# Two conditioned transformer blocks: rotary attention, gated MLP, latent-compressed attention

A Trainium2 kernel in Tile, and a series of changes to it. Each change is traced through the code, then its result is given.

The kernel keeps 32 sequences of 64 tokens as eight units `x_units[u]` of 256 columns with the features on the partitions, and sends each unit through `attention0`, `mlp` (two units per call) and `attention1`. Each of these is a Python generator that emits a piece of instructions and yields a cost and a latency; `Order.run` picks the next piece by rank and by `done / total`, which fixes the order in which the code is emitted. TensorE does the projections, scores, transposes and column means into PSUM banks of the tags `at`, `gu` and `acc`, while VectorE, ScalarE and GpSimd do the normalisation, rotation and softmax in SBUF. The working tiles share rings of few slots per tag; a slot is granted at a tile's first write, in code order within the tag, once an earlier tile's last access is done. The last two units run with buffers that `own` carves out of the weight, `h2` and `act` rings, and the results leave by DMA on the SP queue.

## The inputs

The reference program's inputs, by name, type and shape:

~~~text
x: float32 [32, 64, 512]
pos_BxS: int32 [32, 64]
cond_2048: float32 [32, 512]
L0_cond_ln1_w: float32 [512]
L0_cond_ln1_tw: float32 [512, 512]
L0_cond_ln2_w: float32 [512]
L0_cond_ln2_tw: float32 [512, 512]
L0_cond_Wq: float32 [512, 512]
L0_cond_Wk: float32 [64, 512]
L0_cond_Wv: float32 [64, 512]
L0_cond_Wo: float32 [512, 512]
L0_cond_Wg: float32 [2048, 512]
L0_cond_Wu: float32 [2048, 512]
L0_cond_Wd: float32 [512, 2048]
L1_cond_W_ada: float32 [1024, 512]
L1_cond_b_ada: float32 [1024]
L1_cond_Wq: float32 [512, 512]
L1_cond_Wkd: float32 [128, 512]
L1_cond_Wku: float32 [128, 128]
L1_cond_Wvu: float32 [128, 128]
L1_cond_Wo: float32 [512, 512]
~~~

## The kernel

This version passes the check below.

~~~python
from contextlib import ExitStack
import numpy as np
import concourse.bass as bass
import concourse.tile as tile
from concourse import mybir
from concourse._compat import with_exitstack
from concourse.masks import make_identity
F32 = mybir.dt.float32
I32 = mybir.dt.int32
AF = mybir.ActivationFunctionType
ALU = mybir.AluOpType
AX = mybir.AxisListType
PSUM = bass.MemoryType.PSUM
P = 128
B, S, D = 32, 64, 512
T = B * S
KC = D // P
UT = 256
US = UT // S
NU = T // UT
GT = 512
NG = T // GT
FF = 2048
NF = FF // P
HD0, HALF0 = 64, 32
HD1, HALF1 = 32, 16
NKV1 = 4
LAT = 128
EPS0, EPS1 = 1e-6, 1e-5
INV_FREQ0 = (
    1.0, 0.7498942, 0.56234133, 0.4216965, 0.31622776, 0.23713736,
    0.17782794, 0.13335215, 0.1, 0.074989416, 0.05623413, 0.04216965,
    0.03162278, 0.023713736, 0.017782794, 0.013335215, 0.01, 0.0074989423,
    0.0056234132, 0.004216965, 0.0031622779, 0.0023713738, 0.0017782794, 0.0013335214,
    0.001, 0.0007498942, 0.0005623413, 0.0004216965, 0.0003162278, 0.00023713738,
    0.00017782794, 0.00013335215,
)
TURN = (0.15911865234375, 3.628432750701904e-05, 6.4192136051133275e-09, 1.4247115856860781e-12)
ROUND = 12582912.0
TWO_PI = float(np.nextafter(np.float32(2 * np.pi), np.float32(0)))
C_COND, C_VECS, C_CS1, C_MASK, C_FREQ = 0, KC * B, KC * B + 16, KC * B + 16 + 2 * S, KC * B + 20 + 2 * S
C_ALL = C_FREQ + 1
class Job:
    def __init__(self, pieces, total=1.0, rank=0):
        self.pieces, self.total, self.rank = pieces, total, rank
        self.done, self.ready = 0.0, 0.0
class Order:
    def __init__(self):
        self.now = 0.0
    def run(self, jobs, until=(), width=99):
        waiting = [j for j in jobs if j.rank > 0]
        live = [j for j in jobs if j.rank <= 0]
        while True:
            while waiting and sum(j.rank > 0 for j in live) < width:
                live.append(waiting.pop(0))
            if not live or (until and not any(j in live + waiting for j in until)):
                return live + waiting
            able = [j for j in live if j.ready <= self.now] or [min(live, key=lambda j: j.ready)]
            job = min(able, key=lambda j: (max(j.rank, 0), j.done / j.total))
            self.now = max(self.now, job.ready)
            got = next(job.pieces, None)
            if got is None:
                live.remove(job)
                continue
            cost, latency = got
            self.now += cost
            job.done += cost
            job.ready = self.now + latency
@with_exitstack
def two_blocks(ctx: ExitStack, tc: tile.TileContext, a: dict, out: bass.AP):
    nc = tc.nc
    const = ctx.enter_context(tc.tile_pool(name="const", bufs=1))
    wk = ctx.enter_context(tc.tile_pool(name="wk", bufs=2))
    psum = ctx.enter_context(tc.tile_pool(name="psum", bufs=2, space=PSUM))
    BANKS = {"at": 2, "gu": 2, "acc": 4}
    def bank(tag, name):
        return psum.tile([P, 512], F32, tag=tag, name=name, bufs=BANKS[tag])
    homes = {"now": ("at",), "n": 0}
    def abank(name):
        tags = homes["now"]
        homes["n"] += 1
        return bank(tags[homes["n"] % len(tags)], name)
    def fixed(tag, shape, dtype=F32):
        return const.tile(shape, dtype, tag=tag, name=tag)
    def work(tag, shape, name, bufs=2):
        return wk.tile(shape, F32, tag=tag, name=name, bufs=bufs)
    ident = fixed("ident", [P, P])
    make_identity(nc, ident)
    ones = fixed("ones", [P, P])
    nc.gpsimd.memset(ones, 1.0 / D)
    spread = fixed("spread", [P, US, P])
    nc.gpsimd.memset(spread, 0.0)
    for q in range(US):
        rows = slice(q * HALF0, (q + 1) * HALF0)
        block = ident[rows, rows].unsqueeze(1).to_broadcast([HALF0, 4, HALF0])
        nc.gpsimd.tensor_copy(spread[rows, q].rearrange("p (q f) -> p q f", f=HALF0), block)
    sign_of = fixed("sign_of", [P, 1])
    nc.vector.memset(sign_of[:64], 1.0)
    nc.vector.memset(sign_of[64:], -1.0)
    eps0 = fixed("eps0", [P, 1])
    nc.gpsimd.memset(eps0, EPS0)
    eps1 = fixed("eps1", [P, 1])
    nc.gpsimd.memset(eps1, EPS1)
    small = fixed("small", [P, C_ALL])
    nc.sync.dma_start(small, a["small"])
    condT = small[:, C_COND:C_VECS].rearrange("p (k b) -> p k b", b=B)
    vecs = small[:, C_VECS:C_CS1]
    cs1 = small[:, C_CS1:C_MASK].rearrange("p (w s) -> p w s", s=S)
    kmask = small[:, C_MASK:C_FREQ]
    freq = small[:, C_FREQ:C_ALL]
    kblk0 = [fixed(f"kblk0{i}", [P, US, 2, S]) for i in range(2)]
    vblk0 = [fixed(f"vblk0{i}", [P, US, 2, S]) for i in range(2)]
    vblk1 = [fixed(f"vblk1{i}", [P, US, 2, 2 * HD1]) for i in range(2)]
    s0a = fixed("s0a", [P, KC, B])
    s0b = fixed("s0b", [P, KC, B])
    s1 = fixed("s1", [P, KC, B])
    t1 = fixed("t1", [P, KC, B])
    angle = fixed("angle", [P, 2, NU * S])
    wqkv = fixed("wqkv", [P, KC, 640])
    wo0 = fixed("wo0", [P, KC, D])
    wq1 = fixed("wq1", [P, KC, D])
    wkd = fixed("wkd", [P, KC, LAT])
    wkv1 = fixed("wkv1", [P, 2, P])
    wo1 = fixed("wo1", [P, KC, D])
    x_units = {}
    XB = NU - 1
    def load_x(u):
        xt = work("x", [P, KC, UT], f"x_{u}", XB)
        nc.sync.dma_start(xt, a["x"][u])
        x_units[u] = xt
    MW = 4
    chunks = {}
    def load_chunks(upto):
        for j in range(len(chunks), min(upto, NG * NF)):
            t = work("mw", [P, 3, 512], f"mw_{j}", MW)
            nc.sync.dma_start(t, a["wmlp"][j % NF])
            chunks[j] = t
    mods = []
    def load_mod(i):
        if i < 2:
            t = work("h2", [P, KC, D], f"mod_{i}", 2)
            nc.sync.dma_start(t, a["mod"][i])
            mods.append([t[:, :, c * P : (c + 1) * P] for c in range(KC)])
            return
        mods.append([])
        for j in range(2):
            t = work("mw", [P, KC, D // 2], f"mod_{i}_{j}", MW)
            nc.sync.dma_start(t, a["mod"][i][:, :, j * 256 : (j + 1) * 256])
            mods[i] += [t[:, :, c * P : (c + 1) * P] for c in range(2)]
    load_mod(0)
    load_x(0)
    posi = work("pT", [P, GT], "posi", 3).bitcast(I32)
    nc.sync.dma_start(posi, a["pos"])
    nc.sync.dma_start(wqkv, a["wqkv"])
    load_x(1)
    load_mod(1)
    nc.sync.dma_start(wo0, a["wo0"])
    load_mod(2)
    load_mod(3)
    load_x(2)
    load_x(3)
    def modulation(i):
        dst = (s0a, s0b, s1, t1)[i]
        ps = abank(f"ps_mod{i}")
        for k in range(KC):
            for c in range(KC):
                nc.tensor.matmul(
                    ps[c * B : (c + 1) * B, :P],
                    condT[:, k, :],
                    mods[i][c][:, k, :],
                    start=(k == 0),
                    stop=(k == KC - 1),
                )
        rows = work("latT", [P, UT], f"rows_{i}", 1)[:, :P]
        nc.vector.tensor_copy(rows, ps[:, :P])
        yield 1.2, 0.5
        pt = abank(f"pt_mod{i}")
        nc.tensor.transpose(pt[:, :P], rows, ident)
        got = pt[:, :P].rearrange("p (c b) -> p c b", b=B)
        v = vecs[:, KC * i : KC * (i + 1)].unsqueeze(2).to_broadcast([P, KC, B])
        if i < 2:
            nc.vector.scalar_tensor_tensor(dst, got, 1.0, v, ALU.add, ALU.mult)
        elif i == 2:
            nc.vector.scalar_tensor_tensor(dst, got, 1.0, v, ALU.add, ALU.add)
        else:
            nc.vector.tensor_tensor(dst, got, v, ALU.add)
        yield 0.1, 0.0
    def angles(u0, u1):
        cols = slice(u0 * S, u1 * S)
        def room(tag, name, bufs):
            return work(tag, [P, 512], f"{name}_{u0}", bufs)[:, : (u1 - u0) * S]
        posf, sign = room("u", "posf", 2), room("v", "sign", 2)
        ang, lo, hi, prod = (room("p", n, 4) for n in ("ang", "lo", "hi", "prod"))
        acc, rnd = angle[:, 0, cols], angle[:, 1, cols]
        nc.vector.tensor_copy(posf, posi[:, cols])
        nc.vector.tensor_scalar(sign, posf, 0.0, None, ALU.is_ge)
        nc.vector.tensor_scalar(sign, sign, 2.0, -1.0, ALU.mult, ALU.add)
        nc.vector.tensor_tensor(posf, posf, sign, ALU.mult)
        nc.vector.tensor_scalar(ang, posf, freq, None, ALU.mult)
        nc.vector.scalar_tensor_tensor(lo, ang, 4097.0, ang, ALU.mult, ALU.subtract)
        nc.vector.scalar_tensor_tensor(hi, ang, 4097.0, lo, ALU.mult, ALU.subtract)
        nc.vector.tensor_tensor(lo, ang, hi, ALU.subtract)
        def fraction(dst, src):
            nc.vector.tensor_scalar(rnd, src, ROUND, ROUND, ALU.add, ALU.subtract)
            nc.vector.tensor_tensor(dst, src, rnd, ALU.subtract)
        first = True
        for piece, turn in ((hi, 0), (hi, 1), (lo, 0), (hi, 2), (lo, 1)):
            nc.vector.tensor_scalar(prod, piece, TURN[turn], None, ALU.mult)
            if first:
                fraction(acc, prod)
                first = False
            else:
                fraction(prod, prod)
                nc.vector.tensor_tensor(acc, acc, prod, ALU.add)
        nc.vector.scalar_tensor_tensor(acc, lo, TURN[2], acc, ALU.mult, ALU.add)
        nc.vector.scalar_tensor_tensor(acc, ang, TURN[3], acc, ALU.mult, ALU.add)
        fraction(prod, acc)
        nc.vector.tensor_scalar(lo, prod, 0.25, None, ALU.add)
        fraction(hi, lo)
        nc.scalar.activation(acc, hi, AF.Sin, scale=TWO_PI)
        nc.scalar.activation(rnd, prod, AF.Sin, scale=TWO_PI)
        nc.vector.tensor_tensor(rnd, rnd, sign, ALU.mult)
    def tables(u, r):
        ps = abank(f"tab_{u}").rearrange("p (i b s) -> p i b s", i=2, s=S)
        for b in range(US):
            nc.tensor.matmul(
                ps[:, :, b], spread[:, b], angle[:, :, u * S : (u + 1) * S], start=True, stop=True
            )
        cs = work("cs", [P, 2, UT], f"cs_{u}", 2)
        cos, sin = cs[:, 0], cs[:, 1]
        ps = ps.rearrange("p i b s -> p i (b s)")
        nc.vector.tensor_tensor(cos, ps[:, 0], r, ALU.mult)
        nc.vector.scalar_tensor_tensor(sin, ps[:, 1], sign_of, r, ALU.mult, ALU.mult)
        return cos, sin
    def per_seq(s, u):
        return s[:, :, US * u : US * (u + 1)].unsqueeze(3).to_broadcast([P, KC, US, S])
    def by_seq(ap):
        return ap.rearrange("p c (b s) -> p c b s", s=S)
    def all_chunks(row):
        return row.unsqueeze(1).to_broadcast([P, KC, UT])
    RING = {"h": 4, "p": 4, "pT": 3, "sq": 1, "latT": 1, "kr": 1}
    def space(room, tag, columns, name):
        if room is not None and tag in room:
            return room[tag].pop(0)[:, :columns]
        return work(tag, [P, columns], f"{name}", RING.get(tag, 2))
    def mean_of(t, lean, name):
        if lean:
            ps = abank(name)
            for k in range(KC):
                nc.tensor.matmul(ps[:, :UT], ones, t[:, k], start=(k == 0), stop=(k == KC - 1))
        else:
            nc.gpsimd.tensor_tensor(t[:, 0:2], t[:, 0:2], t[:, 2:4], ALU.add)
            nc.gpsimd.tensor_tensor(t[:, 0], t[:, 0], t[:, 1], ALU.add)
            yield 0.0, 3.5
            ps = abank(name)
            nc.tensor.matmul(ps[:, :UT], ones, t[:, 0], start=True, stop=True)
        return ps[:, :UT]
    def inverse_root(mean, eps, r):
        nc.scalar.activation(r, mean, AF.Sqrt, bias=eps)
        nc.vector.reciprocal(r, r)
    def rms(u, s, h, lean, name):
        x = x_units[u]
        sq = work("h" if lean else "sq", [P, KC, UT], f"sq_{name}", 4 if lean else 1)
        nc.scalar.activation(sq, x, AF.Square)
        if lean:
            c = KC // 2
            for e, part in ((nc.vector, slice(0, c)), (nc.gpsimd, slice(c, KC))):
                to = h[:, part].rearrange("p c (b s) -> p c b s", s=S)
                of = x[:, part].rearrange("p c (b s) -> p c b s", s=S)
                by = s[:, part, US * u : US * (u + 1)].unsqueeze(3).to_broadcast([P, c, US, S])
                e.tensor_tensor(to, of, by, ALU.mult)
            yield 0.0, 1.5
        else:
            nc.gpsimd.tensor_tensor(by_seq(h), by_seq(x), per_seq(s, u), ALU.mult)
        ps = yield from mean_of(sq, lean, f"ms_{name}")
        r = work("r", [P, UT], f"r_{name}", 2)
        inverse_root(ps, eps0, r)
        return r
    def project(ps, w, cols, h):
        for k in range(KC):
            nc.tensor.matmul(ps, w[:, k, cols], h[:, k, :], start=(k == 0), stop=(k == KC - 1))
    def rotate(dst, src, cos, sin, shape, name, room=None):
        rows = dst.shape[0]
        half = rows // 2
        lo, hi = slice(0, half), slice(half, rows)
        u, v = (space(room, tag, 512, f"{tag}_{name}") for tag in "uv")
        def cut(t, r):
            t = t[r, : shape[1] * shape[2]]
            return t.rearrange("p (c t) -> p c t", t=shape[2])
        every = slice(0, rows)
        nc.vector.tensor_tensor(cut(u, every), src[every], cos, ALU.mult)
        nc.vector.tensor_tensor(cut(v, lo), src[hi], sin[hi], ALU.mult)
        nc.vector.tensor_tensor(cut(v, hi), src[lo], sin[lo], ALU.mult)
        nc.gpsimd.tensor_tensor(dst, cut(u, every), cut(v, every), ALU.add)
    def softmax(sc, scale, name, p):
        heads = [P, 8, S]
        s3 = sc.rearrange("p (h k) -> p h k", k=S)
        mx = work("mx", [P, 8], f"mx_{name}", 3)
        nc.vector.tensor_reduce(mx, s3, AX.X, ALU.max)
        p3 = p.rearrange("p (h k) -> p h k", k=S)
        nc.vector.tensor_tensor(p3, s3, mx.unsqueeze(2).to_broadcast(heads), ALU.subtract)
        nc.scalar.activation(p, p, AF.Exp, scale=scale)
        sm = work("sm", [P, 8], f"sm_{name}", 3)
        nc.vector.tensor_reduce(sm, p3, AX.X, ALU.add)
        nc.vector.reciprocal(sm, sm)
        nc.gpsimd.tensor_tensor(p3, p3, sm.unsqueeze(2).to_broadcast(heads), ALU.mult)
        return p
    def turned(p, name, pT):
        pp = abank(f"pp_{name}").rearrange("p (c t) -> p c t", c=KC)
        for c in range(KC):
            nc.tensor.transpose(pp[:, c, :], p[:, c * P : (c + 1) * P], ident)
        nc.scalar.copy(pT, pp.rearrange("p c t -> p (c t)"))
        return pT
    def output(u, cT, w, name, last=False):
        x = x_units[u]
        for h in range(2):
            po = abank(f"po_{name}_{h}").rearrange("p (c t) -> p c t", c=2)
            for c in range(2):
                o = 2 * h + c
                project(po[:, c], w, slice(o * P, (o + 1) * P), cT)
            part = slice(2 * h, 2 * h + 2)
            nc.vector.tensor_tensor(x[:, part], x[:, part], po, ALU.add)
            if last:
                nc.sync.dma_start(out[u][:, part], x[:, part])
            yield 3.4, 0.0
    h2s = {}
    def attention0(u, lean=False, early=None):
        g = u // 2
        half = slice((u % 2) * UT, (u % 2 + 1) * UT)
        kb, vb = kblk0[u % 2], vblk0[u % 2]
        h = work("h", [P, KC, UT], f"h0_{u}", 4)
        norm = rms(u, s0a, h, lean, f"a{u}")
        yield next(norm)
        if early:
            early()
        r = yield from norm
        cos, sin = tables(u, r)
        yield 1.0, 0.0
        qT = work("qT", [P, KC, UT], f"qT0_{u}", 2)
        def query(i):
            q = abank(f"q0_{u}_{i}").rearrange("p (c t) -> p c t", c=2)
            for c in range(2):
                project(q[:, c], wqkv, slice((2 * i + c) * P, (2 * i + c + 1) * P), h)
            two = [P, 2, UT]
            rotate(
                qT[:, 2 * i : 2 * i + 2],
                q,
                cos.unsqueeze(1).to_broadcast(two),
                sin.unsqueeze(1).to_broadcast(two),
                two,
                f"q0_{u}_{i}",
            )
        query(0)
        yield 3.4, 0.0
        kv = abank(f"kv0_{u}")
        project(kv[:, :UT], wqkv, slice(D, D + P), h)
        ku = work("u", [P, 512], f"ku_{u}")[:HD0, :UT]
        kw = work("v", [P, 512], f"kw_{u}")[:HD0, :UT]
        a_, b_ = slice(0, HALF0), slice(HALF0, HD0)
        nc.vector.tensor_tensor(ku, kv[:HD0, :UT], cos[:HD0], ALU.mult)
        nc.vector.tensor_tensor(kw[a_], kv[b_, :UT], sin[HD0 : HD0 + HALF0], ALU.mult)
        nc.vector.tensor_tensor(kw[b_], kv[a_, :UT], sin[a_], ALU.mult)
        vT = work("vT", [P, US, 2, S], f"vT_{u}", 1)
        twice = [HD0, US, 2, S]
        nc.vector.tensor_tensor(
            vT[HD0:],
            kv[HD0:, :UT].rearrange("p (b s) -> p b s", s=S).unsqueeze(2).to_broadcast(twice),
            r[HD0:].rearrange("p (b s) -> p b s", s=S).unsqueeze(2).to_broadcast(twice),
            ALU.mult,
        )
        for i, part in enumerate((a_, b_)):
            for hh in range(2):
                to = slice((2 * i + hh) * HALF0, (2 * i + hh + 1) * HALF0)
                ins = [t[part].rearrange("p (b s) -> p b s", s=S) for t in (ku, kw)]
                nc.vector.tensor_tensor(kb[to, :, hh, :], *ins, ALU.add)
        yield 1.7, 0.0
        query(1)
        yield 3.4, 0.0
        vt = abank(f"vt_{u}").rearrange("p (b d) -> p b d", d=P)
        for b in range(US):
            nc.tensor.transpose(vt[:, b, :HD0], vT[HD0:, b].rearrange("p r s -> p (r s)"), ident[HD0:, HD0:])
        for i in range(2):
            rows = slice(i * S, (i + 1) * S)
            nc.scalar.copy(vb[rows, :, i, :], vt[rows, :, :HD0])
        yield 0.3, 4.5
        ps = []
        for t in range(2):
            sc = abank(f"sc0_{u}_{t}")
            for c in range(KC):
                for b in range(2):
                    rows = slice(b * S, (b + 1) * S)
                    cols = slice((2 * t + b) * S, (2 * t + b + 1) * S)
                    nc.tensor.matmul(
                        sc[rows, c * P : (c + 1) * P],
                        qT[:, c, cols],
                        kb[:, 2 * t + b].rearrange("p h k -> p (h k)"),
                        start=True,
                        stop=True,
                    )
            ps.append(softmax(sc, HD0**-0.5, f"0_{u}_{t}", space(None, "p", 512, f"p0_{u}_{t}")))
            yield 1.0, 5.0 * t
        cT = work("h", [P, KC, UT], f"cT0_{u}", 4)
        for t in range(2):
            pT = turned(ps[t], f"0_{u}_{t}", space(None, "pT", 512, f"pT0_{u}_{t}")).rearrange("p (c t) -> p c t", c=KC)
            yield 0.5, 1.2
            cx = abank(f"cx0_{u}_{t}").rearrange("p (b c s) -> p b c s", b=2, c=KC)
            for b in range(2):
                nc.tensor.matmul(
                    cx[:, b],
                    vb[:, 2 * t + b].rearrange("p r d -> p (r d)"),
                    pT[:, :, b * S : (b + 1) * S],
                    start=True,
                    stop=True,
                )
            to = cT[:, :, t * P : (t + 1) * P].rearrange("p c (b s) -> p b c s", s=S)
            for b in range(2):
                nc.scalar.copy(to[:, b], cx[:, b])
            yield 0.9, 1.5 * t
        yield from output(u, cT, wo0, f"0_{u}")
        if u % 2 == 0:
            h2s[g] = work("h2", [P, KC, GT], f"h2_{g}", 2)
        h = h2s[g][:, :, half]
        r = yield from rms(u, s0b, h, lean, f"b{u}")
        nc.vector.tensor_tensor(h, h, all_chunks(r), ALU.mult)
        yield 0.43, 0.0
    def attention1(u, room=None):
        vb = room["vb"] if room else vblk1[u % 2]
        x = x_units[u]
        lean = room is not None and "h" in room
        def tile4(tag, name):
            return space(room, tag, KC * UT, name).rearrange("p (c t) -> p c t", t=UT)
        h = tile4("h", f"h1_{u}")
        if lean:
            mean = yield from mean_of(x, True, f"mean_{u}")
        else:
            sums = tile4("sq", f"sum_{u}")
            nc.gpsimd.tensor_tensor(sums[:, 0:2], x[:, 0:2], x[:, 2:4], ALU.add)
            nc.gpsimd.tensor_tensor(sums[:, 0], sums[:, 0], sums[:, 1], ALU.add)
            yield 0.0, 3.5
            mean = abank(f"mean_{u}")[:, :UT]
            nc.tensor.matmul(mean, ones, sums[:, 0], start=True, stop=True)
        nc.vector.tensor_tensor(h, x, all_chunks(mean), ALU.subtract)
        sq = tile4("sq", f"sq1_{u}")
        nc.scalar.activation(sq, h, AF.Square)
        nc.gpsimd.tensor_tensor(by_seq(h), by_seq(h), per_seq(s1, u), ALU.mult)
        yield 0.43, 3.0
        var = yield from mean_of(sq, lean, f"var_{u}")
        r = space(room, "r", UT, f"r_c{u}")
        inverse_root(var, eps1, r)
        nc.vector.tensor_tensor(h, h, all_chunks(r), ALU.mult)
        nc.gpsimd.tensor_tensor(by_seq(h), by_seq(h), per_seq(t1, u), ALU.add)
        yield 0.43, 5.5
        lat = abank(f"lat_{u}")
        project(lat[:, :UT], wkd, slice(0, LAT), h)
        latT = space(room, "latT", UT, f"latT_{u}")
        nc.scalar.copy(latT, lat[:, :UT])
        yield 1.7, 0.0
        qT = tile4("qT", f"qT1_{u}")
        cos, sin = cs1[:, 0, :], cs1[:, 1, :]
        def query(i):
            q = abank(f"q1_{u}_{i}")
            for c in range(2):
                project(q[:, c * UT : (c + 1) * UT], wq1, slice((2 * i + c) * P, (2 * i + c + 1) * P), h)
            many = [P, 2 * US, S]
            rotate(
                qT[:, 2 * i : 2 * i + 2].rearrange("p c (b s) -> p (c b) s", s=S),
                q.rearrange("p (c s) -> p c s", s=S),
                cos.unsqueeze(1).to_broadcast(many),
                sin.unsqueeze(1).to_broadcast(many),
                many,
                f"q1_{u}_{i}",
                room,
            )
        query(0)
        yield 3.4, 0.0
        kv = abank(f"kv1_{u}")
        nc.tensor.matmul(kv[:, :UT], wkv1[:, 0], latT, start=True, stop=True)
        for t in range(2):
            nc.tensor.matmul(
                kv[:, UT + t * P : UT + (t + 1) * P], latT[:, t * P : (t + 1) * P], wkv1[:, 1], start=True, stop=True
            )
        kr = space(room, "kr", UT, f"kr_{u}").rearrange("p (b s) -> p b s", s=S)
        few = [P, US, S]
        rotate(
            kr,
            kv[:, :UT].rearrange("p (b s) -> p b s", s=S),
            cos.unsqueeze(1).to_broadcast(few),
            sin.unsqueeze(1).to_broadcast(few),
            few,
            f"k1_{u}",
            room,
        )
        kb = space(room, "kb1", KC * UT, f"kb1_{u}").rearrange("p (b g s) -> p b g s", b=US, g=NKV1)
        wide = [P, US, NKV1, S]
        mask = kmask.unsqueeze(1).unsqueeze(3).to_broadcast(wide)
        nc.gpsimd.tensor_tensor(kb, kr.unsqueeze(2).to_broadcast(wide), mask, ALU.mult)
        for t in range(2):
            for b in range(2):
                v = kv[b * S : (b + 1) * S, UT + t * P : UT + (t + 1) * P]
                v = v.rearrange("p (m r d) -> p m r d", m=2, r=2)
                for r in range(2):
                    nc.scalar.copy(
                        vb[r * S : (r + 1) * S, 2 * t + b, :, r * HD1 : (r + 1) * HD1], v[:, :, r, :]
                    )
        yield 0.9, 0.0
        query(1)
        yield 3.4, 4.5
        cT = tile4("h", f"cT1_{u}")
        def scores(t, h_):
            sc = abank(f"sc1_{u}_{t}_{h_}")
            for j in range(2):
                for b in range(2):
                    cols = slice((2 * t + b) * S, (2 * t + b + 1) * S)
                    nc.tensor.matmul(
                        sc[b * S : (b + 1) * S, j * 256 : (j + 1) * 256],
                        qT[:, 2 * h_ + j, cols],
                        kb[:, 2 * t + b].rearrange("p g k -> p (g k)"),
                        start=True,
                        stop=True,
                    )
            name = f"1_{u}_{t}_{h_}"
            return softmax(sc, HD1**-0.5, name, space(room, "p", 512, f"p{name}"))
        def context(t, ps):
            pTs = []
            for h_ in range(2):
                name = f"1_{u}_{t}_{h_}"
                pT = turned(ps[h_], name, space(room, "pT", 512, f"pT{name}"))
                pTs.append(pT.rearrange("p (j m t) -> p j m t", j=2, m=2))
                yield 0.5, 1.2 * h_
            cx = abank(f"cx1_{u}_{t}").rearrange("p (b c s) -> p b c s", b=2, c=KC)
            for h_ in range(2):
                for b in range(2):
                    for m in range(2):
                        nc.tensor.matmul(
                            cx[m * S : (m + 1) * S, b, 2 * h_ : 2 * h_ + 2, :],
                            vb[:, 2 * t + b, m, :],
                            pTs[h_][:, :, m, b * S : (b + 1) * S],
                            start=True,
                            stop=True,
                        )
            to = cT[:, :, t * P : (t + 1) * P].rearrange("p c (b s) -> p b c s", s=S)
            for b in range(2):
                nc.scalar.copy(to[:, b], cx[:, b])
            yield 1.0, 1.5 * t
        ps = []
        for t in range(2):
            for h_ in range(2):
                ps.append(scores(t, h_))
                yield 1.0, 0.0 if lean and not t else 5.0 * h_
            if not lean:
                yield from context(t, ps[-2:])
        if lean:
            yield from context(0, ps[:2])
            yield from context(1, ps[2:])
        yield from output(u, cT, wo1, f"1_{u}", True)
    def mlp(g):
        h = h2s[g]
        accs = [bank("acc", f"down_{g}_{c}") for c in range(KC)]
        def down(f, act):
            w = chunks[g * NF + f][:, 2]
            for c in range(KC):
                nc.tensor.matmul(accs[c], w[:, c * P : (c + 1) * P], act, start=(f == 0), stop=(f == NF - 1))
            load_chunks(g * NF + f + 1 + MW)
        before = None
        for f in range(NF):
            w = chunks[g * NF + f]
            gate, up = bank("gu", f"gate_{g}_{f}"), bank("gu", f"up_{g}_{f}")
            for ps, i in ((gate, 0), (up, 1)):
                for k in range(KC):
                    nc.tensor.matmul(
                        ps, w[:, i, k * P : (k + 1) * P], h[:, k, :], start=(k == 0), stop=(k == KC - 1)
                    )
                if i == 0:
                    sg = work("sg", [P, GT], f"sg_{g}_{f}", 2)
                    nc.scalar.activation(sg, gate, AF.Silu)
                yield 3.4, 0.0
            act = work("act", [P, GT], f"act_{g}_{f}", 3)
            nc.vector.tensor_tensor(act, sg, up, ALU.mult)
            if before is not None:
                down(*before)
                yield 3.4, 0.0
            before = f, act
        down(*before)
        for i in range(2):
            x = x_units[2 * g + i]
            for c in range(KC):
                nc.vector.tensor_tensor(x[:, c], x[:, c], accs[c][:, i * UT : (i + 1) * UT], ALU.add)
        yield 3.4, 0.0
    A0, A1, M = 24.0, 24.0, 164.0
    order = Order()
    def first(u, rank=0):
        return Job(attention0(u), A0, rank)
    def second(u, rank=0):
        return Job(attention1(u), A1, rank)
    def other_mods():
        for i in range(1, 4):
            yield from modulation(i)
    def after(*jobs):
        for j in jobs:
            yield from j
    def early():
        angles(0, 2)
        for z in (kblk0[0], vblk0[0], kblk0[1], vblk0[1], *vblk1):
            nc.gpsimd.memset(z, 0.0)
    everywhere = ("at", "gu", "acc", "acc")
    homes["now"] = everywhere
    for _ in modulation(0):
        pass
    head = [Job(attention0(u, True, early if u == 0 else None), A0, 1 + u) for u in range(2)]
    rest = order.run([*head, Job(other_mods(), 5.4, 3)], until=(head[0],))
    load_chunks(MW)
    for w, key in ((wq1, "wq1"), (wkd, "wkd"), (wkv1, "wkv1"), (wo1, "wo1")):
        nc.sync.dma_start(w, a[key])
    for u in range(4, XB):
        load_x(u)
    def pair(g):
        for u in (2 * g, 2 * g + 1):
            yield from attention0(u, early=(lambda: angles(u, u + 2)) if u % 2 == 0 else None)
    pairs = [Job(pair(g), 2 * A0, 4) for g in range(1, NG)]
    rest = order.run([*rest, pairs[0]], until=(head[1],), width=2)
    homes["now"] = ("at",)
    for g in range(NG):
        if g == 2:
            load_x(7)
        now = Job(mlp(g), M)
        jobs = [*rest, now]
        if g + 1 < NG:
            if g:
                jobs.append(pairs[g])
            pairs[g].rank = 0
        if g == 1:
            jobs.append(Job(attention1(0), A1))
        elif g == 2:
            jobs.append(Job(after(attention1(1), attention1(2)), 2 * A1))
        elif g == 3:
            chain = after(attention1(3), attention1(4), attention1(5, {"vb": vblk1[1]}))
            jobs.append(Job(chain, 2.5 * A1))
        rest = order.run(jobs, until=(now, *pairs[g : g + 1]))
    homes["now"] = everywhere
    def own(i, vb):
        big = [work("mw", [P, 1536], f"own_mw{i}_{j}", MW) for j in range(2)]
        eight = work("h2", [P, 2048], f"own_h2{i}", 2)
        sq = big[1][:, :1024]
        u, v = big[1][:, 1024:], work("act", [P, 512], f"own_v{i}", 3)
        return {
            "vb": vb,
            "h": [big[0][:, :1024], sq],
            "sq": [sq],
            "latT": [big[0][:, 1024:1280]],
            "kr": [big[0][:, 1280:]],
            "u": [u] * 3,
            "v": [v] * 3,
            "p": [eight[:, j * 512 : (j + 1) * 512] for j in range(4)],
            "pT": [u, v] * 2,
        }
    nc.gpsimd.memset(vblk0[0], 0.0)
    rooms = [own(0, vblk1[0]), own(1, vblk0[0])]
    for tag, ring, cols in (("qT", "h", 1024), ("kb1", "h", 1024), ("r", "sg", UT)):
        rooms[1][tag] = [work(ring, [P, cols], f"own_{tag}", RING.get(ring, 2))]
    order.run([*rest, *(Job(attention1(6 + i, room), A1, 1 + i) for i, room in enumerate(rooms))])
def _lay(w):
    return np.ascontiguousarray(w.T.reshape(-1, P, w.shape[0]).transpose(1, 0, 2))
def _column(v):
    return v.reshape(-1, P).T
def kernel(**inputs):
    import concourse.bacc as bacc
    from concourse.bass_utils import run_bass_kernel_spmd as run
    i = {k: np.asarray(v) for k, v in inputs.items()}
    wq0 = i["L0_cond_Wq"].reshape(4, 2, 2, HALF0, D).transpose(0, 2, 1, 3, 4).reshape(D, D)
    wq1 = i["L1_cond_Wq"].reshape(NKV1, 4, 2, HALF1, D).transpose(1, 2, 0, 3, 4).reshape(D, D)
    wku = i["L1_cond_Wku"].reshape(NKV1, 2, HALF1, LAT).transpose(1, 0, 2, 3).reshape(P, LAT)
    wo1 = i["L1_cond_Wo"].reshape(D, NKV1, 4, HD1).transpose(0, 2, 1, 3).reshape(D, D)
    f1 = 1.0 / 10000.0 ** (np.arange(0, HD1, 2) / HD1)
    e1 = f1[np.arange(P) % HALF1][:, None] * np.arange(S)[None, :]
    sign = np.where(np.arange(P) < 64, 1.0, -1.0)[:, None]
    cs1 = np.concatenate([np.cos(e1), sign * np.sin(e1)], 1).astype(np.float32)
    mask = (np.arange(P)[:, None] % 64 // HALF1 == np.arange(NKV1)).astype(np.float32)
    freq = np.tile(np.array(INV_FREQ0, np.float32), 4)[:, None]
    lay_mod = np.concatenate([_lay(i[k]) for k in ("L0_cond_ln1_tw", "L0_cond_ln2_tw", "L1_cond_W_ada")], 2)
    by_unit = i["x"].reshape(NU, UT, KC, P).transpose(0, 3, 2, 1)
    wg, wu = (_lay(i[k]).reshape(P, KC, NF, P).transpose(2, 0, 1, 3) for k in ("L0_cond_Wg", "L0_cond_Wu"))
    wd = i["L0_cond_Wd"].T.reshape(NF, P, D)
    arrays = {
        "x": np.ascontiguousarray(by_unit),
        "pos": np.repeat(i["pos_BxS"].reshape(NU, US, S).transpose(1, 0, 2).reshape(US, 1, GT), HALF0, 1).reshape(P, GT),
        "small": np.concatenate(
            [
                _lay(i["cond_2048"]).reshape(P, KC * B),
                _column(i["L0_cond_ln1_w"]),
                _column(i["L0_cond_ln2_w"]),
                _column(i["L1_cond_b_ada"]),
                cs1,
                mask,
                freq,
            ],
            1,
        ),
        "mod": np.ascontiguousarray(lay_mod.reshape(P, KC, 4, D).transpose(2, 0, 1, 3)),
        "wqkv": _lay(np.concatenate([wq0, i["L0_cond_Wk"], i["L0_cond_Wv"]], 0)),
        "wo0": _lay(i["L0_cond_Wo"]),
        "wmlp": np.stack([wg.reshape(NF, P, 512), wu.reshape(NF, P, 512), wd], 2),
        "wq1": _lay(wq1),
        "wkd": _lay(i["L1_cond_Wkd"]),
        "wkv1": np.stack([wku.T, i["L1_cond_Wvu"].T], 1),
        "wo1": _lay(wo1),
    }
    arrays = {k: np.ascontiguousarray(v) for k, v in arrays.items()}
    nc = bacc.Bacc("TRN2", target_bir_lowering=False, num_devices=1)
    aps = {
        k: nc.dram_tensor(f"in_{k}", v.shape, mybir.dt.from_np(v.dtype), kind="ExternalInput").ap()
        for k, v in arrays.items()
    }
    out = nc.dram_tensor("out_x", (NU, P, KC, UT), F32, kind="ExternalOutput").ap()
    with tile.TileContext(nc) as tc:
        two_blocks(tc, aps, out)
    r = run(nc, [{f"in_{k}": v for k, v in arrays.items()}], core_ids=[0])
    return r.results[0]["out_x"].transpose(0, 3, 2, 1).reshape(B, S, D)
~~~

## The check

Each version is built for the chip and then run in the instruction-level simulator with its race detector on. The run must end, and the outputs must be finite and agree with the reference within bounds. A version can fail by a data race (a PSUM bank conflict among them), a semaphore race, a deadlock, NaN or inf, wrong values, a read of memory that it has not written, or a refusal by the build. The simulator fills memory that was never written with NaN and refuses most reads of bytes that still belong to an earlier tile. Tile gives a tile its slot at its first write; tiles of one tag take their slots in the order in which the code first writes them, while other ready work may be reordered; a deadlock over slots is found when the kernel is built.

## Change 1, to the kernel above

~~~diff
--- before.py
+++ after.py
@@ -47,13 +47,13 @@
 class Order:
     def __init__(self):
         self.now = 0.0
-    def run(self, jobs, until=(), width=99):
+    def run(self, jobs, until=None, width=99):
         waiting = [j for j in jobs if j.rank > 0]
         live = [j for j in jobs if j.rank <= 0]
         while True:
             while waiting and sum(j.rank > 0 for j in live) < width:
                 live.append(waiting.pop(0))
-            if not live or (until and not any(j in live + waiting for j in until)):
+            if not live or (until is not None and until not in live):
                 return live + waiting
             able = [j for j in live if j.ready <= self.now] or [min(live, key=lambda j: j.ready)]
             job = min(able, key=lambda j: (max(j.rank, 0), j.done / j.total))
@@ -607,7 +607,7 @@
     for _ in modulation(0):
         pass
     head = [Job(attention0(u, True, early if u == 0 else None), A0, 1 + u) for u in range(2)]
-    rest = order.run([*head, Job(other_mods(), 5.4, 3)], until=(head[0],))
+    rest = order.run([*head, Job(other_mods(), 5.4, 3)], until=head[0])
     load_chunks(MW)
     for w, key in ((wq1, "wq1"), (wkd, "wkd"), (wkv1, "wkv1"), (wo1, "wo1")):
         nc.sync.dma_start(w, a[key])
@@ -617,7 +617,7 @@
         for u in (2 * g, 2 * g + 1):
             yield from attention0(u, early=(lambda: angles(u, u + 2)) if u % 2 == 0 else None)
     pairs = [Job(pair(g), 2 * A0, 4) for g in range(1, NG)]
-    rest = order.run([*rest, pairs[0]], until=(head[1],), width=2)
+    rest = order.run([*rest, pairs[0]], until=head[1])
     homes["now"] = ("at",)
     for g in range(NG):
         if g == 2:
@@ -635,7 +635,7 @@
         elif g == 3:
             chain = after(attention1(3), attention1(4), attention1(5, {"vb": vblk1[1]}))
             jobs.append(Job(chain, 2.5 * A1))
-        rest = order.run(jobs, until=(now, *pairs[g : g + 1]))
+        rest = order.run(jobs, until=now)
     homes["now"] = everywhere
     def own(i, vb):
         big = [work("mw", [P, 1536], f"own_mw{i}_{j}", MW) for j in range(2)]
~~~

The change makes `until` a single job tested against `live`, drops `width=2`, and ends each loop run on `now` alone. Two things are to be checked: whether `pairs[g]` has emitted every write of `h2s[g + 1]` before `mlp(g + 1)` emits its reads, and whether `pairs[0]`, admitted beside `head[1]`, leaves an order of first writes whose slots can all be granted.

One `attention0` outside the head yields costs of 21.83, so `pair(g)` spends 43.66 of `2 * A0` = 48; its last write of `h2s`, the multiplication by `all_chunks(r)`, is taken at 43.23/48 = 0.901. `mlp(g)` yields 48 costs of 3.4 with no latency, so it is always able and ends at 163.2/164 = 0.995. When it first passes 0.901, at 149.6, it has 13.6 left, and the pair has one wait of 3.5. The pair leaves `live` before `now`, so `mlp(g + 1)` reads a full tile, and the two-job tuple would have ended the run at the same step.

In the first run `other_mods` has six pieces costing 3.9. Stepping the loop, the last is taken at 30.5, in a wait of `head[0]`, which still has both `output` pieces to emit. The second run thus holds `head[1]` and `pairs[0]` only, which `width=2` also admitted; the emission order is the kernel's own. Across yields these two keep at most 2 + 2 `p` tiles of 4, `posi` and one `pT` each of 3, and one `r` each of 2; `angles(2, 4)`, which takes 4 `p` tiles in one piece, is emitted after the last `turned` of `head[1]`.

Verdict: it passes the check.

Result: the version passed the check.

## Change 2, on top of change 1

~~~diff
--- before.py
+++ after.py
@@ -586,7 +586,7 @@
             for c in range(KC):
                 nc.vector.tensor_tensor(x[:, c], x[:, c], accs[c][:, i * UT : (i + 1) * UT], ALU.add)
         yield 3.4, 0.0
-    A0, A1, M = 24.0, 24.0, 164.0
+    A0, A1, M = 21.0, 24.0, 164.0
     order = Order()
     def first(u, rank=0):
         return Job(attention0(u), A0, rank)
~~~

The change lowers `A0`, the estimated length of `attention0` that `Order.run` divides by, from 24.0 to 21.0. Two things are to be checked: whether the tags shared by `attention0` and `attention1` still get their slots without a cycle in the new interleaving, and whether `pairs[g]` has emitted its last write of `h2s[g + 1]` when `order.run(jobs, until=now)` returns.

Tags `h2` and `r` have two slots each. `h2_3` is first written in `rms` of unit 6, and `r_b6` is read by the multiplication into it. `r_a7` is last read by the `vT` multiplication on `kv0_7`. Stepping the loop beside `mlp(2)` emits `r_b6`, `r_a7`, `r_c2`, then `lat_2`, then `kv0_7`; the last two are `at` banks, and `lat_2` reads `h` after its multiplication by `r_c2`.

`pair(g)` now divides by 42. After its second `output` it stands at 43.23/42 = 1.029, while `mlp(g)`, always able, ends at 163.2/164 = 0.995. The closing `rms` of units 3 and 5 stays in `rest` until the last `order.run`, so `r_b3` and `r_b5` follow `r_c2`.

`h2_3` waits for `h2_1` or `h2_2`; their last writes need `r_b3` and `r_b5`, queued behind `r_c2`; `r_c2` waits for `r_b6`, which waits for `h2_3`, or for `r_a7`, which waits for `kv0_7` behind `lat_2` behind `r_c2`. The build finds this circle before `mlp(1)` can read unit 3's unwritten half of `h2_1`.

Verdict: it deadlocks.

Result: the version deadlocked.

~~~text
DeadlockException: Deadlock detected!
Tile h2_3_2794 (needed by I-2797, InstTensorTensor from kernel.py::274) is waiting for a slot of tag 'h2' of pool 'wk' (bufs=2); all of that tag's slots are held by h2_1_988, h2_2_1790.
Tile r_c2_2883 (needed by I-2884, InstActivation from kernel.py::259) is waiting for a slot of tag 'r' of pool 'wk' (bufs=2); all of that tag's slots are held by r_a7_2844, r_b6_2822.
Tile mw_52_3377 (needed by I-3378, InstDMACopy from kernel.py::136) is waiting for a slot of tag 'mw' of pool 'wk' (bufs=4); all of that tag's slots are held by mw_48_3175, mw_49_3250, mw_50_3302, mw_51_3319.
If the tiles on a line above must be live at the same time, raise bufs= for their tag or give some of them another tag.
  line 714, in kernel: with tile.TileContext(nc) as tc:
~~~

## Change 3, to the kernel above

~~~diff
--- before.py
+++ after.py
@@ -506,25 +506,25 @@
         query(1)
         yield 3.4, 4.5
         cT = tile4("h", f"cT1_{u}")
-        def scores(t, h_):
-            sc = abank(f"sc1_{u}_{t}_{h_}")
-            for j in range(2):
-                for b in range(2):
-                    cols = slice((2 * t + b) * S, (2 * t + b + 1) * S)
-                    nc.tensor.matmul(
-                        sc[b * S : (b + 1) * S, j * 256 : (j + 1) * 256],
-                        qT[:, 2 * h_ + j, cols],
-                        kb[:, 2 * t + b].rearrange("p g k -> p (g k)"),
-                        start=True,
-                        stop=True,
-                    )
-            name = f"1_{u}_{t}_{h_}"
-            return softmax(sc, HD1**-0.5, name, space(room, "p", 512, f"p{name}"))
-        def context(t, ps):
+        for t in range(2):
+            ps = []
+            for h_ in range(2):
+                sc = abank(f"sc1_{u}_{t}_{h_}")
+                for j in range(2):
+                    for b in range(2):
+                        cols = slice((2 * t + b) * S, (2 * t + b + 1) * S)
+                        nc.tensor.matmul(
+                            sc[b * S : (b + 1) * S, j * 256 : (j + 1) * 256],
+                            qT[:, 2 * h_ + j, cols],
+                            kb[:, 2 * t + b].rearrange("p g k -> p (g k)"),
+                            start=True,
+                            stop=True,
+                        )
+                ps.append(softmax(sc, HD1**-0.5, f"1_{u}_{t}_{h_}", space(room, "p", 512, f"p1_{u}_{t}_{h_}")))
+                yield 1.0, 5.0 * h_
             pTs = []
             for h_ in range(2):
-                name = f"1_{u}_{t}_{h_}"
-                pT = turned(ps[h_], name, space(room, "pT", 512, f"pT{name}"))
+                pT = turned(ps[h_], f"1_{u}_{t}_{h_}", space(room, "pT", 512, f"pT1_{u}_{t}_{h_}"))
                 pTs.append(pT.rearrange("p (j m t) -> p j m t", j=2, m=2))
                 yield 0.5, 1.2 * h_
             cx = abank(f"cx1_{u}_{t}").rearrange("p (b c s) -> p b c s", b=2, c=KC)
@@ -542,17 +542,8 @@
             for b in range(2):
                 nc.scalar.copy(to[:, b], cx[:, b])
             yield 1.0, 1.5 * t
-        ps = []
-        for t in range(2):
-            for h_ in range(2):
-                ps.append(scores(t, h_))
-                yield 1.0, 0.0 if lean and not t else 5.0 * h_
-            if not lean:
-                yield from context(t, ps[-2:])
-        if lean:
-            yield from context(0, ps[:2])
-            yield from context(1, ps[2:])
-        yield from output(u, cT, wo1, f"1_{u}", True)
+        yield from output(u, cT, wo1, f"1_{u}")
+        nc.sync.dma_start(out[u], x)
     def mlp(g):
         h = h2s[g]
         accs = [bank("acc", f"down_{g}_{c}") for c in range(KC)]
~~~

The change folds `scores` and `context` into one loop over `t` for every room, and stores `x` with one DMA after `output`. Two things are to be checked: whether each buffer popped from `room["p"]` and `room["pT"]` has had its earlier contents read before it is rewritten, and whether the DMA to `out[u]` follows both additions into `x` and covers the whole unit.

`room["p"]` of units 6 and 7 holds the four 512-column quarters of `eight`, and each is popped once: two at `t = 0`, two at `t = 1`. `room["pT"]` is `[u, v] * 2`. The `"u"` and `"v"` pops belong to `rotate` for `query(0)`, `kr` and `query(1)`, whose GpSimd additions are emitted before the loop over `t`. At `t = 0` `turned` fills `u` and `v`, and the `cx` matmuls read both before the `turned` calls of `t = 1` are emitted; the access tracking turns each rewrite into a wait on those reads.

`output` adds into `x[:, 0:2]` and then `x[:, 2:4]`; the DMA follows both, and `x` and `out[u]` are both `[P, KC, UT]`. Unit 0's job stands at 25.06/24 after `output`, above the 0.995 at which `mlp` ends, so its store is emitted by the last `order.run`, behind `load_x(7)`, which needs a slot of `XB` = 7. That store takes no slot and depends only on the additions into `x_0`, so it can be scheduled ahead of the load. The last run has no `until`, so all eight stores are emitted.

Verdict: it passes the check.

Result: the version passed the check.

## Change 4, on top of change 3

This one passes the check and is taken as given; later changes start from it.

~~~diff
--- before.py
+++ after.py
@@ -47,13 +47,13 @@
 class Order:
     def __init__(self):
         self.now = 0.0
-    def run(self, jobs, until=(), width=99):
+    def run(self, jobs, until=None, width=99):
         waiting = [j for j in jobs if j.rank > 0]
         live = [j for j in jobs if j.rank <= 0]
         while True:
             while waiting and sum(j.rank > 0 for j in live) < width:
                 live.append(waiting.pop(0))
-            if not live or (until and not any(j in live + waiting for j in until)):
+            if not live or (until is not None and until not in live):
                 return live + waiting
             able = [j for j in live if j.ready <= self.now] or [min(live, key=lambda j: j.ready)]
             job = min(able, key=lambda j: (max(j.rank, 0), j.done / j.total))
@@ -426,7 +426,7 @@
     def attention1(u, room=None):
         vb = room["vb"] if room else vblk1[u % 2]
         x = x_units[u]
-        lean = room is not None and "h" in room
+        lean = room is not None
         def tile4(tag, name):
             return space(room, tag, KC * UT, name).rearrange("p (c t) -> p c t", t=UT)
         h = tile4("h", f"h1_{u}")
@@ -577,7 +577,7 @@
             for c in range(KC):
                 nc.vector.tensor_tensor(x[:, c], x[:, c], accs[c][:, i * UT : (i + 1) * UT], ALU.add)
         yield 3.4, 0.0
-    A0, A1, M = 24.0, 24.0, 164.0
+    A0, A1, M = 21.0, 24.0, 164.0
     order = Order()
     def first(u, rank=0):
         return Job(attention0(u), A0, rank)
@@ -593,62 +593,55 @@
         angles(0, 2)
         for z in (kblk0[0], vblk0[0], kblk0[1], vblk0[1], *vblk1):
             nc.gpsimd.memset(z, 0.0)
-    everywhere = ("at", "gu", "acc", "acc")
-    homes["now"] = everywhere
+    homes["now"] = ("at", "gu", "acc", "acc")
     for _ in modulation(0):
         pass
-    head = [Job(attention0(u, True, early if u == 0 else None), A0, 1 + u) for u in range(2)]
-    rest = order.run([*head, Job(other_mods(), 5.4, 3)], until=(head[0],))
+    head = [
+        Job(attention0(0, True, early), A0, 1),
+        Job(attention0(1, True), A0, 2),
+        Job(other_mods(), 5.4, 3),
+    ]
+    order.run(head)
     load_chunks(MW)
     for w, key in ((wq1, "wq1"), (wkd, "wkd"), (wkv1, "wkv1"), (wo1, "wo1")):
         nc.sync.dma_start(w, a[key])
     for u in range(4, XB):
         load_x(u)
-    def pair(g):
-        for u in (2 * g, 2 * g + 1):
-            yield from attention0(u, early=(lambda: angles(u, u + 2)) if u % 2 == 0 else None)
-    pairs = [Job(pair(g), 2 * A0, 4) for g in range(1, NG)]
-    rest = order.run([*rest, pairs[0]], until=(head[1],), width=2)
     homes["now"] = ("at",)
+    angles(2, NU)
+    held = {0: (), 1: (0,), 2: (1, 2), 3: (3, 4)}
     for g in range(NG):
         if g == 2:
             load_x(7)
-        now = Job(mlp(g), M)
-        jobs = [*rest, now]
+        jobs = [Job(mlp(g), M)]
         if g + 1 < NG:
-            if g:
-                jobs.append(pairs[g])
-            pairs[g].rank = 0
-        if g == 1:
-            jobs.append(Job(attention1(0), A1))
-        elif g == 2:
-            jobs.append(Job(after(attention1(1), attention1(2)), 2 * A1))
-        elif g == 3:
-            chain = after(attention1(3), attention1(4), attention1(5, {"vb": vblk1[1]}))
-            jobs.append(Job(chain, 2.5 * A1))
-        rest = order.run(jobs, until=(now, *pairs[g : g + 1]))
-    homes["now"] = everywhere
+            jobs.append(Job(after(attention0(2 * g + 2), attention0(2 * g + 3)), 2 * A0))
+        if held[g]:
+            jobs.append(Job(after(*(attention1(u) for u in held[g])), len(held[g]) * A1))
+        order.run(jobs)
+    homes["now"] = ("at", "gu", "acc", "acc")
     def own(i, vb):
         big = [work("mw", [P, 1536], f"own_mw{i}_{j}", MW) for j in range(2)]
         eight = work("h2", [P, 2048], f"own_h2{i}", 2)
+        p = [eight[:, j * 512 : (j + 1) * 512] for j in range(4)]
         sq = big[1][:, :1024]
-        u, v = big[1][:, 1024:], work("act", [P, 512], f"own_v{i}", 3)
         return {
             "vb": vb,
             "h": [big[0][:, :1024], sq],
             "sq": [sq],
             "latT": [big[0][:, 1024:1280]],
             "kr": [big[0][:, 1280:]],
-            "u": [u] * 3,
-            "v": [v] * 3,
-            "p": [eight[:, j * 512 : (j + 1) * 512] for j in range(4)],
-            "pT": [u, v] * 2,
+            "u": [big[1][:, 1024:]] * 3,
+            "v": [work("act", [P, 512], f"own_v{i}", 3)] * 3,
+            "p": p[:2] * 2,
+            "pT": p[2:] * 2,
         }
     nc.gpsimd.memset(vblk0[0], 0.0)
-    rooms = [own(0, vblk1[0]), own(1, vblk0[0])]
+    rooms = [{"vb": vblk1[1]}, own(0, vblk1[0]), own(1, vblk0[0])]
     for tag, ring, cols in (("qT", "h", 1024), ("kb1", "h", 1024), ("r", "sg", UT)):
-        rooms[1][tag] = [work(ring, [P, cols], f"own_{tag}", RING.get(ring, 2))]
-    order.run([*rest, *(Job(attention1(6 + i, room), A1, 1 + i) for i, room in enumerate(rooms))])
+        rooms[2][tag] = [work(ring, [P, cols], f"own_{tag}", RING.get(ring, 2))]
+    tail = [Job(attention1(5 + i, room), A1, 1 + i) for i, room in enumerate(rooms)]
+    order.run(tail, width=3)
 def _lay(w):
     return np.ascontiguousarray(w.T.reshape(-1, P, w.shape[0]).transpose(1, 0, 2))
 def _column(v):
~~~

## Change 5, on top of change 4

~~~diff
--- before.py
+++ after.py
@@ -311,17 +311,14 @@
             nc.tensor.transpose(pp[:, c, :], p[:, c * P : (c + 1) * P], ident)
         nc.scalar.copy(pT, pp.rearrange("p c t -> p (c t)"))
         return pT
-    def output(u, cT, w, name, last=False):
+    def output(u, cT, w, name):
         x = x_units[u]
         for h in range(2):
             po = abank(f"po_{name}_{h}").rearrange("p (c t) -> p c t", c=2)
             for c in range(2):
                 o = 2 * h + c
                 project(po[:, c], w, slice(o * P, (o + 1) * P), cT)
-            part = slice(2 * h, 2 * h + 2)
-            nc.vector.tensor_tensor(x[:, part], x[:, part], po, ALU.add)
-            if last:
-                nc.sync.dma_start(out[u][:, part], x[:, part])
+            nc.vector.tensor_tensor(x[:, 2 * h : 2 * h + 2], x[:, 2 * h : 2 * h + 2], po, ALU.add)
             yield 3.4, 0.0
     h2s = {}
     def attention0(u, lean=False, early=None):
@@ -577,7 +574,7 @@
             for c in range(KC):
                 nc.vector.tensor_tensor(x[:, c], x[:, c], accs[c][:, i * UT : (i + 1) * UT], ALU.add)
         yield 3.4, 0.0
-    A0, A1, M = 21.0, 24.0, 164.0
+    A0, A1, M = 24.0, 24.0, 164.0
     order = Order()
     def first(u, rank=0):
         return Job(attention0(u), A0, rank)
~~~

The change removes the `last` parameter and its store from `output`, and sets `A0` back to 24.0. Two things are to be checked: whether every unit's `out[u]` is written by a DMA outside `output`, with no caller passing `last`, and whether the interleaving that `Order.run` makes with the new total lets all tiles of the shared tags get their slots.

`attention0` calls `output(u, cT, wo0, f"0_{u}")` and `attention1` calls it with `wo1` and `f"1_{u}"`: four arguments, four parameters. The version it starts from passes `last` nowhere. `attention1` ends with `nc.sync.dma_start(out[u], x)`, `held` covers units 0 to 4, `tail` covers 5 to 7, and every run empties `live`, so eight stores are emitted.

At `g` = 0 `A0` reorders a pair only against `mlp`, and the two first write no common tag; a pair and an `attention1` job share a run at `g` = 1 and 2. Across yields the two keep at most 2 + 2 `p` of 4, 1 + 2 `pT` of 3, 1 + 1 `qT` of 2, 1 + 1 `h` of 4 and one `r`; `at` banks are read in the piece that writes them. Of the tags with one slot, only `sq` is kept by both.

At a stage's start `sq_a` and `sum` are written and read in one order. With 48 as divisor, `sq_b6` and `sq_a7` are read by `ms_b6` and `ms_a7` before `sum_2` is written at 25.06/48 = 0.522, and `var_2` is emitted well before `sq_b7` at 0.901. The readers' banks follow the order of the `sq` tiles, so no circle forms.

Verdict: it passes the check.

Result: the version passed the check.

## Change 6, on top of change 4

~~~diff
--- before.py
+++ after.py
@@ -311,17 +311,14 @@
             nc.tensor.transpose(pp[:, c, :], p[:, c * P : (c + 1) * P], ident)
         nc.scalar.copy(pT, pp.rearrange("p c t -> p (c t)"))
         return pT
-    def output(u, cT, w, name, last=False):
+    def output(u, cT, w, name):
         x = x_units[u]
         for h in range(2):
             po = abank(f"po_{name}_{h}").rearrange("p (c t) -> p c t", c=2)
             for c in range(2):
                 o = 2 * h + c
                 project(po[:, c], w, slice(o * P, (o + 1) * P), cT)
-            part = slice(2 * h, 2 * h + 2)
-            nc.vector.tensor_tensor(x[:, part], x[:, part], po, ALU.add)
-            if last:
-                nc.sync.dma_start(out[u][:, part], x[:, part])
+            nc.vector.tensor_tensor(x[:, 2 * h : 2 * h + 2], x[:, 2 * h : 2 * h + 2], po, ALU.add)
             yield 3.4, 0.0
     h2s = {}
     def attention0(u, lean=False, early=None):
@@ -426,7 +423,7 @@
     def attention1(u, room=None):
         vb = room["vb"] if room else vblk1[u % 2]
         x = x_units[u]
-        lean = room is not None
+        lean = room is not None and "h" in room
         def tile4(tag, name):
             return space(room, tag, KC * UT, name).rearrange("p (c t) -> p c t", t=UT)
         h = tile4("h", f"h1_{u}")
~~~

The change removes the `last` path from `output` and makes `lean` require an "h" entry in `room`, so unit 5 takes the non-lean branches. Two things are to be checked: whether `sum_5` and `sq1_5` can take the single "sq" slot in turn, each fully read before the next is written, and whether every `out[u]` is still stored without the `last` path.

Unit 5's room is `{"vb": vblk1[1]}`, without `"h"` or `"sq"`, so `lean` is false and both `tile4("sq", ...)` calls go to the ring `sq` with one slot. The ring's user before the tail is `sq1_4`, whose accesses were all emitted when the run of `g = 3` emptied `live`. Units 6 and 7 stay lean and pop `sq` from `own`, so nobody else asks for the slot. `sum_5` gets two GpSimd additions, and after the yield the `mean` matmul reads `sums[:, 0]`; that is its last access. `sq1_5` is first written later in the same piece, by `AF.Square`, so its slot waits only on earlier work. Two additions and the `var` matmul then read `sq1_5`. The sums keep `x` unchanged, and `ones` still divides by `D`.

`output` is called with four arguments in both attentions, which its signature takes. The store is `nc.sync.dma_start(out[u], x)` after both halves are added, over all of `[P, KC, UT]`. `held` names units 0 to 4, `tail` runs 5 to 7, and no run has an `until`, so every unit is stored.

Verdict: it passes the check.

Result: the version passed the check.
